# A change to a kernel

A Trainium2 kernel in Tile for eight cores. Each change is traced through the code before it is run; then its result is given, and at the end why.

## The inputs

From the reference program:

~~~python
kernel_name = 'mk_adj_resnorm_d2_adj_64_8d294f'
def setup_float32(seed: int = 0):
    np.random.seed(seed)
    _w = jnp.asarray
    def _rec_inputs():
        import jax
        import jax.numpy as jnp
        _gk = jax.random.key(0)
        x = -0.006082 + 1.001 * jax.random.normal(jax.random.fold_in(_gk, 1), (128, 128, 64), jnp.float32)
        _a = jax.random.bernoulli(jax.random.fold_in(_gk, 2), 0.03125, (128, 128, 128))
        _a = jnp.logical_or(_a, jnp.swapaxes(_a, -1, -2))
        _a = jnp.logical_or(_a, jnp.eye(128, dtype=bool))
        _af = _a.astype(jnp.float32)
        _af = _af * jax.random.uniform(jax.random.fold_in(_gk, 3), (128, 128, 128), jnp.float32, 0.05, 4.42607)
        adj = _af
        return x, adj
    x, adj = _rec_inputs()
    def _L0_gnn_setup():
        import jax, jax.numpy as jnp
        import numpy as np
        key = jax.random.key(0)
        ks = jax.random.split(key, 6)
        B, N, F, H, O = (2, 512, 64, 192, 64)
        x = jax.random.normal(ks[0], (B, N, F), dtype=jnp.float32)
        adj = jax.random.normal(ks[1], (B, N, N), dtype=jnp.float32)
        W1 = jax.random.normal(ks[2], (2 * F, H), dtype=jnp.float32) * (1.0 / np.sqrt(2 * F))
        b1 = jax.random.normal(ks[3], (H,), dtype=jnp.float32) * 0.02
        W2 = jax.random.normal(ks[4], (H, O), dtype=jnp.float32) * (1.0 / np.sqrt(H))
        b2 = jax.random.normal(ks[5], (O,), dtype=jnp.float32) * 0.02
        return {'x': x, 'adj': adj, 'W1': W1, 'b1': b1, 'W2': W2, 'b2': b2}
    _L0_gnn_all = _L0_gnn_setup()
    _L0_gnn_in = {k: v for k, v in _L0_gnn_all.items() if k in ('W1', 'b1', 'W2', 'b2', )}
    del _L0_gnn_all
    def _L1_gnn_setup():
        import jax, jax.numpy as jnp
        import numpy as np
        key = jax.random.key(0)
        ks = jax.random.split(key, 8)
        B, N, D, H, O = (4, 4096, 64, 128, 64)
        feat = jax.random.normal(ks[0], (B, N, D), dtype=jnp.float32)
        adj = jax.random.uniform(ks[1], (B, N, N), dtype=jnp.float32)
        def lin(k, fan_in, fan_out):
            k1, k2 = jax.random.split(k)
            bound = 1.0 / np.sqrt(fan_in)
            W = jax.random.uniform(k1, (fan_in, fan_out), minval=-bound, maxval=bound, dtype=jnp.float32)
            b = jax.random.uniform(k2, (fan_out,), minval=-bound, maxval=bound, dtype=jnp.float32)
            return (W, b)
        W1, b1 = lin(ks[2], D, H)
        W2, b2 = lin(ks[3], H, H)
        W3, b3 = lin(ks[4], H, O)
        return {'feat': feat, 'adj': adj, 'W1': W1, 'b1': b1, 'W2': W2, 'b2': b2, 'W3': W3, 'b3': b3}
    _L1_gnn_all = _L1_gnn_setup()
    _L1_gnn_in = {k: v for k, v in _L1_gnn_all.items() if k in ('W1', 'b1', 'W2', 'b2', 'W3', 'b3', )}
    del _L1_gnn_all
    return {
        "x": x,
        "adj": adj,
        "L0_gnn_W1": _L0_gnn_in["W1"],
        "L0_gnn_b1": _L0_gnn_in["b1"],
        "L0_gnn_W2": _L0_gnn_in["W2"],
        "L0_gnn_b2": _L0_gnn_in["b2"],
        "L1_gnn_W1": _L1_gnn_in["W1"],
        "L1_gnn_b1": _L1_gnn_in["b1"],
        "L1_gnn_W2": _L1_gnn_in["W2"],
        "L1_gnn_b2": _L1_gnn_in["b2"],
        "L1_gnn_W3": _L1_gnn_in["W3"],
        "L1_gnn_b3": _L1_gnn_in["b3"],
    }
def setup_inputs():
    return {k: jnp.asarray(v).astype(jnp.bfloat16) for k, v in setup_float32(0).items()}
~~~

## The kernel

This version passes the check below. Lines that stand in the diff are not repeated here, as marked.

~~~python
import numpy as np
import ml_dtypes
from contextlib import ExitStack
from concourse import mybir
import concourse.bass as bass
from concourse.libnrt import PhysicalAddress, get_dma_mask_from_physical
from concourse.libnrt_rust import logical_to_physical_core_id
BF = mybir.dt.bfloat16
F32 = mybir.dt.float32
OP = mybir.AluOpType
ACTF = mybir.ActivationFunctionType
ENG = mybir.EngineType
NB = 16
N = 128
F = 64
H = 192
EPS = 1e-5
BIG = 8192.0
BLOCKS = [
    [(1, 128, 0, 0, 0, 0), (2, 128, 0, 0, 0, 0), (3, 128, 0, 0, 0, 0), (4, 128, 0, 0, 0, 0)],
    [(5, 128, 24, 4, 25, 2), (6, 128, 23, 4, 26, 2), (7, 126, 22, 4, 0, 0), (10, 82, 19, 6, 0, 0)],
    [(8, 114, 21, 4, 0, 0), (9, 100, 20, 6, 0, 0), (11, 64, 18, 8, 0, 0), (12, 48, 17, 10, 0, 0),
     (13, 36, 16, 14, 0, 0), (14, 26, 15, 18, 0, 0)],
]
VL = 18
VR = 2
EXT = VL + N + VR
# ... lines 28 to 33 stand in the diff
        off = 0
        for (d, m, dl, l, dr, r) in blk:
            res.append((bi, off, d, m, dl, l, dr, r))
            off += m + l + r
    return res
ALL = _blocks()
def _cnt():
    c = np.zeros(N, np.float32)
    for (_, _, d, m, dl, l, dr, r) in ALL:
        c[:m] += 1
        c[:l] += 1
        c[:r] += 1
    return c
def input_shard_spec():
    C = ("core_a", "core_b", "hbm")
    return {"x": (C, None, None), "adj": (C, None, None)}
def kernel(tc, ins, outs):
    nc = tc.nc
    x, adj, out = ins["x"], ins["adj"], outs[0]
# ... lines 53 to 59 stand in the diff
    iext = np.repeat(iext[None, :], N, 0)
    sel = np.zeros((N, N))
    selb = np.zeros((N, N))
    for p in range(N):
# ... lines 64 to 73 stand in the diff
        wk = st.enter_context(tc.sbuf_pool(name="wk", bufs=2))
        rp = st.enter_context(tc.sbuf_pool(name="rp", bufs=6))
        zp = st.enter_context(tc.psum_pool(name="zp", bufs=5))
        pp = st.enter_context(tc.psum_pool(name="pp", bufs=2))
        yp = st.enter_context(tc.psum_pool(name="yp", bufs=1))
        adjT = big.tile([N, NB, N], BF, name="adjT")
        xz = big.tile([N, NB // 2, 2, 2, F], BF, name="xz")
        cbt = cp.tile([N, NCB], BF, name="cbt")
        cft = cp.tile([N, 4], F32, name="cft")
        w1t = cp.tile([N, H], BF, name="w1t")
        def load_adjT(g):
# ... lines 85 to 129 stand in the diff
        G.dma_start(out=G2[:], in_=ins["L1_gnn_W2"][:, :])
        G.dma_start(out=G3[:], in_=ins["L1_gnn_W3"][:, :])
# ... lines 132 to 145 stand in the diff
        R = big.tile([N, NB, EXT], BF, name="R")
# ... lines 147 to 153 stand in the diff
        def ps():
# ... lines 155 to 269 stand in the diff
        def main_z(p):
            a = 2 * p
            rs = [rp.tile([N, E], BF, name="r") for _ in range(3)]
            rstore[p] = rs
            for u in range(2):
# ... lines 275 to 281 stand in the diff
        def main_zb(p):
            a = 2 * p
            zs = []
            for bi in range(3):
# ... lines 286 to 292 stand in the diff
                evac(2, bi, rstore[p][2], zs[bi], p)
        ystore = {}
        def w2a(p):
            a = 2 * p
# ... lines 297 to 303 stand in the diff
                    PE.matmul(Y[64 * h:64 * h + 64, VL - l:VL + m + rr], lhsT=W2A[:], rhs=rs[h][:, o:o + l + m + rr], start=st_, stop=True, skip_group_check=True)
                st_ = False
        def w2b(p):
            Y = ystore[p]
            rs = rstore[p]
            for (bi, off, d, m, dl, l, dr, rr) in ALL:
                o = BANKO[bi] + off
                PE.matmul(Y[:, VL - l:VL + m + rr], lhsT=W2B[:], rhs=rs[2][:, o:o + l + m + rr], start=False, stop=True, skip_group_check=True)
# ... lines 312 to 348 stand in the diff
            V.tensor_scalar(e[:], e[:], 1.0, -1.0, OP.min, OP.add)
            V.scalar_tensor_tensor(dst, src[:], bias, e[:], OP.add, OP.max)
        def layer1(g):
            b0 = 4 * g
            ag = ps()
            for q in range(2):
                for h in range(2):
                    b = b0 + 2 * q + h
                    PE.matmul(ag[64 * h:64 * h + 64, q * N:(q + 1) * N], lhsT=x1[:, b, :], rhs=adjT[:, b, :], start=True, stop=True, skip_group_check=True)
# ... lines 358 to 364 stand in the diff
                PE.matmul(h1p[:, h * 256:(h + 1) * 256], lhsT=G1z[:, h, :], rhs=agb[:], start=True, stop=True, skip_group_check=True)
            h1 = wk.tile([N, 512], BF, name="h1")
            elu(h1p, gbf[:, 0:1], h1[:])
            yield
            h2p = ps()
            PE.matmul(h2p[:], lhsT=G2[:], rhs=h1[:], start=True, stop=True)
            h2 = wk.tile([N, 512], BF, name="h2")
            elu(h2p, gbf[:, 1:2], h2[:])
            yield
            o3 = ps()
            iv = I_.rearrange("p (j c) -> p j c", c=4)
            for c in range(4):
                for t in range(2):
                    for b in range(4):
                        q, h = b // 2, b % 2
                        oc = o3[32 * b:32 * b + 32, c * F:(c + 1) * F]
                        if t == 0:
# ... lines 382 to 431 stand in the diff
        with tc.collective(replica_groups=[list(range(8))], shared_outs=[every[:]], sems=1) as cc:
            (recv,) = cc.sems
            for arm in tc.SwitchCoreId([ENG.Pool]):
                me = arm.logical % 8
                phys = [logical_to_physical_core_id(arm.logical - me + r, arm.node_id_4) for r in range(8)]
                dst = PhysicalAddress.from_phys(phys[0], node_id=arm.node_id_4)
                masks = [get_dma_mask_from_physical(p_, phys[0]) for p_ in phys]
                if me == 0:
                    cc.wait_entry_barrier(synchronizes=[every[:]])
                    cc.wait_inc(recv, sum(bin(m).count("1") for m in masks[1:]), acquire=[every[:]])
                    G.dma_start(out=ov[:, 4:32, :], in_=every[:, 1:8].rearrange("p r g f -> p (r g) f"))
                else:
                    cc.remote_dma(flat(every[:, me, :, :]), flat(fin[:]), remote_sem=recv,
                                  pid=dst.pnc, routing_id=dst.rid, dma_engine_mask=masks[me])
~~~

## The check

Each version is built for the chip and then run in the instruction-level simulator with its race detector on. The run must end, and the outputs must be finite and agree with the reference within bounds. A version can fail by a data race, a semaphore race, a deadlock, NaN or inf, wrong values, a read of memory that it has not written, or a refusal by the build. The simulator fills memory that was never written with NaN and refuses most reads of bytes that still belong to an earlier tile. Tile gives a tile its slot at its first write; tiles of one tag take their slots in the order in which the code first writes them, while other ready work may be reordered; a deadlock over slots is found when the kernel is built.

## Change 1, to the kernel above

~~~diff
--- before.py
+++ after.py
@@ -28,6 +28,7 @@
 BANKW = [sum(m + l + r for (_, m, _, l, _, r) in blk) for blk in BLOCKS]
 BANKO = [0, BANKW[0], BANKW[0] + BANKW[1]]
 E = sum(BANKW)
+NMAX = 4
 def _blocks():
     res = []
     for bi, blk in enumerate(BLOCKS):
@@ -53,7 +54,7 @@
     V, S, PE, G = nc.vector, nc.scalar, nc.tensor, nc.gpsimd
     ii = np.arange(N)
     ident = np.eye(N)
-    up = np.triu(np.ones((N, N)), 1) + BIG * np.eye(N)
+    up = np.triu(np.ones((N, N)), 1) - BIG * np.eye(N)
     tcmp = np.where(ii[:, None] < ii[None, :], 0.5, -0.5)
     ones = np.ones((N, N))
     iext = np.concatenate([np.arange(VL)[::-1], np.arange(N), np.arange(VR)])
@@ -64,10 +65,11 @@
         sel[p % 64, p] = 1
         sel[64 + p % 64, p] = 1
         selb[64 + p % 64, p] = -1
-    cb = np.concatenate([ones, -ones, tcmp, up, ident, sel, selb, iext], 1).astype(ml_dtypes.bfloat16)
+    cen = np.kron(np.eye(2), np.eye(F) - np.ones((F, F)) / F)
+    cb = np.concatenate([ones, -ones, tcmp, up, iext, ident, cen, sel, selb], 1).astype(ml_dtypes.bfloat16)
     NCB = cb.shape[1]
     cb_d = nc.inline_tensor(cb, name="cb")
-    cf_d = nc.inline_tensor(np.stack([ii, np.full(N, -(BIG - 1)), _cnt(), -0.5 * np.ones(N)], 1).astype(np.float32), name="cf")
+    cf_d = nc.inline_tensor(np.stack([ii, np.full(N, BIG + 1), _cnt(), np.full(N, EPS)], 1).astype(np.float32), name="cf")
     with ExitStack() as st:
         cp = st.enter_context(tc.sbuf_pool(name="const", bufs=1))
         big = st.enter_context(tc.sbuf_pool(name="big", bufs=1))
@@ -85,45 +87,44 @@
             nc.sync.dma_start_transpose(
                 out=adjT[:, 4 * g:4 * g + 4, :].rearrange("p b j -> p (b j)"),
                 in_=adj[4 * g:4 * g + 4].rearrange("b j k -> (b j) k"))
-        load_adjT(0)
-        nc.scalar.dma_start(out=cbt[:, 0:4 * N], in_=cb_d[:, 0:4 * N])
-        nc.scalar.dma_start(out=cft[:], in_=cf_d[:, :])
-        nc.scalar.dma_start(out=cbt[:, 4 * N:], in_=cb_d[:, 4 * N:])
-        V.memset(xz[:, :, 0, 1, :], 0.0)
-        V.memset(xz[:, :, 1, 0, :], 0.0)
-        xv = x.rearrange("(p h) j f -> h j p f", h=2)
-        for h in range(2):
-            nc.scalar.dma_start(out=xz[:, :, h, h, :], in_=xv[h])
-        nc.sync.dma_start(out=w1t[:], in_=ins["L0_gnn_W1"][:, :])
-        load_adjT(1)
-        load_adjT(2)
-        load_adjT(3)
-        def cslice(i):
-            return cbt[:, i * N:(i + 1) * N]
-        ONE, NEG, TC, U_, I_, SEL, SELB = [cslice(i) for i in range(7)]
-        IE = cbt[:, 7 * N:7 * N + EXT]
-        piota = cft[:, 0:1]
-        nbig = cft[:, 1:2]
-        cntc = cft[:, 2:3]
-        w2 = ins["L0_gnn_W2"]
+        WA = cp.tile([N, 3, N], BF, name="WA")
+        WB = cp.tile([N, 2 * H + 2 * F], BF, name="WB")
         W2A = cp.tile([N, F], BF, name="W2A")
         W2B = cp.tile([N, N], BF, name="W2B")
         b1c = cp.tile([N, 2], BF, name="b1c")
-        b1 = ins["L0_gnn_b1"]
         b2b = cp.tile([N, F], BF, name="b2b")
         G1z = cp.tile([N, 2, N], BF, name="G1z")
         G2 = cp.tile([N, N], BF, name="G2")
         G3 = cp.tile([N, F], BF, name="G3")
         gb = cp.tile([N, 2], BF, name="gb")
         g3b = cp.tile([N, F], BF, name="g3b")
+        w2 = ins["L0_gnn_W2"]
+        b1 = ins["L0_gnn_b1"]
+        C0 = 4 * N + EXT
+        G.memset(WA[:], 0.0)
+        G.memset(WB[:], 0.0)
         G.memset(W2B[:], 0.0)
         G.memset(G1z[:], 0.0)
-        nc.sync.dma_start(out=b1c[:, 0:1], in_=b1[0:128].rearrange("(p o) -> p o", o=1))
+        V.memset(xz[:, :, 0, 1, :], 0.0)
+        V.memset(xz[:, :, 1, 0, :], 0.0)
+        xv = x.rearrange("(p h) j f -> h j p f", h=2)
+        xtv = x.rearrange("(p h) j f -> h p j f", h=2)
+        load_adjT(0)
+        nc.scalar.dma_start(out=cbt[:, 0:C0], in_=cb_d[:, 0:C0])
+        nc.sync.dma_start(out=w1t[:], in_=ins["L0_gnn_W1"][:, :])
+        nc.scalar.dma_start(out=cbt[:, C0:], in_=cb_d[:, C0:])
+        nc.scalar.dma_start(out=cft[:], in_=cf_d[:, :])
         for h in range(2):
-            nc.sync.dma_start(out=b1c[64 * h:64 * h + 64, 1:2], in_=b1[128:192].rearrange("(p o) -> p o", o=1))
-        G.dma_start(out=W2A[:], in_=w2[0:128, :])
+            nc.sync.dma_start(out=xz[:, :, h, h, :], in_=xv[h])
+        nc.scalar.dma_start(out=W2A[:], in_=w2[0:128, :])
+        nc.scalar.dma_start(out=b1c[:, 0:1], in_=b1[0:128].rearrange("(p o) -> p o", o=1))
+        load_adjT(1)
+        load_adjT(2)
+        load_adjT(3)
         for h in range(2):
-            G.dma_start(out=W2B[64 * h:64 * h + 64, 64 * h:64 * h + 64], in_=w2[128:192, :])
+            hs = slice(64 * h, 64 * h + 64)
+            G.dma_start(out=W2B[hs, hs], in_=w2[128:192, :])
+            G.dma_start(out=b1c[hs, 1:2], in_=b1[128:192].rearrange("(p o) -> p o", o=1))
         G.dma_start(out=b2b[:], in_=ins["L0_gnn_b2"].rearrange("(o f) -> o f", o=1).broadcast_to([N, F]))
         for h in range(2):
             G.dma_start(out=G1z[64 * h:64 * h + 64, h, :], in_=ins["L1_gnn_W1"][:, :])
@@ -132,14 +133,27 @@
         G.dma_start(out=gb[:, 0:1], in_=ins["L1_gnn_b1"].rearrange("(p o) -> p o", o=1))
         G.dma_start(out=gb[:, 1:2], in_=ins["L1_gnn_b2"].rearrange("(p o) -> p o", o=1))
         G.dma_start(out=g3b[:], in_=ins["L1_gnn_b3"].rearrange("(o f) -> o f", o=1).broadcast_to([N, F]))
+        def cslice(i):
+            return cbt[:, i * N:(i + 1) * N]
+        ONE, NEG, TC, U_ = [cslice(i) for i in range(4)]
+        IE = cbt[:, 4 * N:C0]
+        I_, CEN, SEL, SELB = [cbt[:, C0 + i * N:C0 + (i + 1) * N] for i in range(4)]
+        pbig = cft[:, 1:2]
+        cntc = cft[:, 2:3]
+        epsc = cft[:, 3:4]
         b1f = cp.tile([N, 2], F32, name="b1f")
-        V.tensor_copy(b1f[:], b1c[:])
         gbf = cp.tile([N, 2], F32, name="gbf")
-        G.tensor_copy(gbf[:], gb[:])
-        WA = cp.tile([N, 3, N], BF, name="WA")
-        WB = cp.tile([N, 2, H], BF, name="WB")
-        G.memset(WA[:], 0.0)
-        G.memset(WB[:], 0.0)
+        cst = cp.tile([N, 5, 6], F32, name="cst")
+        cmv = cp.tile([N, 5, 2], F32, name="cmv")
+        ncen = [0]
+        def center(src, rows, name):
+            i = ncen[0]
+            ncen[0] += 1
+            dst = cp.tile([N, F], BF, name=name)
+            V.bn_stats(cst[rows, i, :], src)
+            V.bn_aggr(cmv[rows, i, :], cst[rows, i, :])
+            V.tensor_scalar(dst[rows, :], src, cmv[rows, i, 0:1], None, OP.subtract)
+            return dst
         mT = big.tile([N, NB, N], BF, name="mT")
         Pm = big.tile([N, NB, EXT], BF, name="Pm")
         PmT = big.tile([N, NB, N], BF, name="PmT")
@@ -147,7 +161,9 @@
         Sg = big.tile([N, NB, E], BF, name="Sg")
         xsT = big.tile([N, NB // 2, EXT], BF, name="xsT")
         xT = big.tile([N, NB // 2, N], BF, name="xT")
-        Pk = big.tile([N, NB, H], BF, name="Pk")
+        Pk = big.tile([N, NB // 2, 2 * H + 2 * F], BF, name="Pk")
+        AT = big.tile([N, NB // 2, 3, N], BF, name="AT")
+        M4 = big.tile([N, NB, EXT], BF, name="M4")
         Bw = big.tile([N, NB, F], BF, name="Bw")
         x1 = big.tile([N, NB, F], BF, name="x1")
         fin = big.tile([N, 4, 256], BF, name="fin")
@@ -155,115 +171,144 @@
             return pp.tile([N, 512], F32, name="pst", tag="pp")
         def flat(ap):
             return ap.rearrange("p a b -> p (a b)")
+        WT = cp.tile([N, 2, N], BF, name="WT")
         def weights():
             w = ps()
             PE.matmul(w[:, 0:H], lhsT=SEL, rhs=w1t[:], start=True, stop=True, skip_group_check=True)
             PE.matmul(w[:, H:2 * H], lhsT=SELB, rhs=w1t[:], start=False, stop=True, skip_group_check=True)
+            wt = ps()
+            PE.matmul(wt[:, 0:N], lhsT=w1t[:, 0:128], rhs=SELB, start=True, stop=True, skip_group_check=True)
+            PE.matmul(wt[0:64, N:2 * N], lhsT=w1t[:, 128:192], rhs=SELB, start=False, stop=True, skip_group_check=True)
+            S.copy(WT[:, 0, :], wt[:, 0:N])
+            S.copy(WT[0:64, 1, :], wt[0:64, N:2 * N])
             for h in range(2):
                 hs = slice(64 * h, 64 * h + 64)
-                S.copy(WA[hs, h, :], w[hs, 0:128])
-                S.copy(WA[hs, 2, hs], w[hs, 128:192])
-                S.copy(WB[hs, h, :], w[hs, H:2 * H])
-        def prep(g):
-            b0 = 4 * g
-            bs = slice(b0, b0 + 4)
+                S.copy(WB[hs, h * H:h * H + H], w[hs, H:2 * H])
+                V.tensor_copy(WA[hs, h, :], w[hs, 0:128])
+                V.tensor_copy(WA[hs, 2, hs], w[hs, 128:192])
+            yield
+            v = ps()
+            PE.matmul(v[:, 0:F], lhsT=WT[:, 0, :], rhs=W2A[:], start=True, stop=False, skip_group_check=True)
+            PE.matmul(v[:, 0:F], lhsT=WT[0:64, 1, :], rhs=W2B[0:64, 0:64], start=False, stop=True, skip_group_check=True)
+            for h in range(2):
+                hs = slice(64 * h, 64 * h + 64)
+                S.copy(WB[hs, 2 * H + h * F:2 * H + h * F + F], v[hs, 0:F])
+            yield
+        cens = {}
+        def center_weights():
+            V.tensor_copy(b1f[:], b1c[:])
+            cens["W2A"] = center(W2A[:], slice(0, N), "W2Ac")
+            cens["W2B"] = W2Bc = cp.tile([N, N], BF, name="W2Bc")
+            G.memset(W2Bc[:], 0.0)
+            for h in range(2):
+                hs = slice(64 * h, 64 * h + 64)
+                V.bn_stats(cst[hs, 4, :], W2B[hs, hs])
+                V.bn_aggr(cmv[hs, 4, :], cst[hs, 4, :])
+                V.tensor_scalar(W2Bc[hs, hs], W2B[hs, hs], cmv[hs, 4, 0:1], None, OP.subtract)
+            cens["b2b"] = center(b2b[:], slice(0, N), "b2c")
+            cens["G3"] = center(G3[:], slice(0, N), "G3c")
+            cens["g3b"] = center(g3b[:], slice(0, N), "g3c")
+            V.tensor_copy(gbf[:], gb[:])
+        def sgen(bs, small):
+            for (bi, off, d, m, dl, l, dr, r) in ALL:
+                o = BANKO[bi] + off
+                V.tensor_scalar(Sg[:, bs, o + l:o + l + m], R[:, bs, VL:VL + m], float(d), None, OP.is_equal)
+                if l:
+                    small.tensor_scalar(Sg[:, bs, o:o + l], R[:, bs, VL - l:VL], float(dl), None, OP.is_equal)
+                if r:
+                    small.tensor_scalar(Sg[:, bs, o + l + m:o + l + m + r], R[:, bs, VL + N:VL + N + r], float(dr), None, OP.is_equal)
+        def prep(b0, nb, small):
+            npair = nb // 2
+            p0 = b0 // 2
+            bs = slice(b0, b0 + nb)
             V.tensor_scalar(mT[:, bs, :], adjT[:, bs, :], 0.0, None, OP.is_gt)
             D = ps()
-            PE.matmul(D[:], lhsT=ONE, rhs=flat(mT[:, bs, :]), start=True, stop=False)
-            for b in range(4):
-                PE.matmul(D[:, b * N:(b + 1) * N], lhsT=mT[:, b0 + b, :], rhs=NEG, start=False, stop=(b == 3))
+            PE.matmul(D[:, 0:nb * N], lhsT=ONE, rhs=flat(mT[:, bs, :]), start=True, stop=False)
+            for b in range(nb):
+                PE.matmul(D[:, b * N:(b + 1) * N], lhsT=mT[:, b0 + b, :], rhs=NEG, start=False, stop=(b == nb - 1))
             comp = wk.tile([N, 4, N], BF, name="comp")
-            V.tensor_tensor(comp[:], D[:].rearrange("p (b j) -> p b j", b=4), TC[:, None, :].broadcast_to([N, 4, N]), OP.is_lt)
+            V.tensor_tensor(comp[:, 0:nb, :], D[:, 0:nb * N].rearrange("p (b j) -> p b j", b=nb), TC[:, None, :].broadcast_to([N, nb, N]), OP.is_lt)
             rn = ps()
-            for b in range(4):
+            for b in range(nb):
                 PE.matmul(rn[:, b * N:(b + 1) * N], lhsT=mT[:, b0 + b, :], rhs=U_, start=True, stop=True, skip_group_check=True)
             Rn = wk.tile([N, 4, N], BF, name="Rn")
-            S.activation(flat(Rn[:]), rn[:], ACTF.Relu, bias=nbig)
+            S.activation(flat(Rn[:])[:, 0:nb * N], rn[:, 0:nb * N], ACTF.Identity, bias=pbig)
             yield
             pc = ps()
-            for b in range(4):
+            for b in range(nb):
                 PE.matmul(pc[:, b:b + 1], lhsT=comp[:, b, :], rhs=ONE[:, 0:1], start=True, stop=True, skip_group_check=True)
-                PE.matmul(pc[:, 4 + b:5 + b], lhsT=mT[:, b0 + b, :], rhs=ONE[:, 0:1], start=True, stop=True, skip_group_check=True)
-            posc = wk.tile([N, 4], F32, name="posc")
-            V.tensor_copy(posc[:], pc[:, 0:4])
+                PE.matmul(pc[:, nb + b:nb + b + 1], lhsT=mT[:, b0 + b, :], rhs=ONE[:, 0:1], start=True, stop=True, skip_group_check=True)
+            posc = wk.tile([N, 8], F32, name="posc")
+            V.tensor_copy(posc[:, 0:2 * nb], pc[:, 0:2 * nb])
             degc = wk.tile([N, 4], BF, name="degc")
-            for b in range(4):
+            for b in range(nb):
                 V.tensor_scalar(Pm[:, b0 + b, :], IE, posc[:, b:b + 1], None, OP.is_equal)
-            V.tensor_copy(degc[:], pc[:, 4:8])
-            yield
-            for q in range(2):
+            G.tensor_copy(degc[:, 0:nb], posc[:, nb:2 * nb])
+            yield
+            for q in range(npair):
                 rk = ps()
                 for b in range(2):
                     PE.matmul(rk[:, b * EXT:(b + 1) * EXT], lhsT=Rn[:, 2 * q + b, :], rhs=Pm[:, b0 + 2 * q + b, :],
                               start=True, stop=True, skip_group_check=True)
                 S.copy(flat(R[:, b0 + 2 * q:b0 + 2 * q + 2, :]), rk[:, 0:2 * EXT])
-                if q == 0:
+                if q == 0 and npair > 1:
                     yield
-            for (bi, off, d, m, dl, l, dr, r) in ALL:
-                o = BANKO[bi] + off
-                if l:
-                    V.tensor_scalar(Sg[:, bs, o:o + l], R[:, bs, VL - l:VL], float(dl), None, OP.is_equal)
-                V.tensor_scalar(Sg[:, bs, o + l:o + l + m], R[:, bs, VL:VL + m], float(d), None, OP.is_equal)
-                if r:
-                    V.tensor_scalar(Sg[:, bs, o + l + m:o + l + m + r], R[:, bs, VL + N:VL + N + r], float(dr), None, OP.is_equal)
+            sgen(bs, small)
+            V.tensor_scalar(M4[:, bs, VL:VL + N], R[:, bs, VL:VL + N], float(NMAX), None, OP.is_le)
             yield
             t1 = ps()
-            for q in range(2):
+            for q in range(npair):
                 for h in range(2):
-                    PE.matmul(t1[:, q * N:(q + 1) * N], lhsT=xz[:, 2 * g + q, h, :, :].rearrange("p c f -> p (c f)"), rhs=I_,
+                    PE.matmul(t1[:, q * N:(q + 1) * N], lhsT=xz[:, p0 + q, h, :, :].rearrange("p c f -> p (c f)"), rhs=I_,
                               start=(h == 0), stop=(h == 1), skip_group_check=True)
-            S.copy(flat(xT[:, 2 * g:2 * g + 2, :]), t1[:, 0:2 * N])
+            S.copy(flat(xT[:, p0:p0 + npair, :]), t1[:, 0:npair * N])
             t2 = ps()
-            for q in range(2):
+            for q in range(npair):
                 for h in range(2):
-                    PE.matmul(t2[:, q * EXT:(q + 1) * EXT], lhsT=xz[:, 2 * g + q, h, :, :].rearrange("p c f -> p (c f)"),
+                    PE.matmul(t2[:, q * EXT:(q + 1) * EXT], lhsT=xz[:, p0 + q, h, :, :].rearrange("p c f -> p (c f)"),
                               rhs=Pm[:, b0 + 2 * q + h, :], start=(h == 0), stop=(h == 1), skip_group_check=True)
-            S.copy(flat(xsT[:, 2 * g:2 * g + 2, :]), t2[:, 0:2 * EXT])
-            yield
-            for q in range(2):
+            S.copy(flat(xsT[:, p0:p0 + npair, :]), t2[:, 0:npair * EXT])
+            yield
+            for q in range(npair):
                 t3 = ps()
-                PE.matmul(t3[:, 0:2 * H], lhsT=xT[:, 2 * g + q, :], rhs=flat(WB[:]), start=True, stop=True)
-                S.copy(flat(Pk[:, b0 + 2 * q:b0 + 2 * q + 2, :]), t3[:, 0:2 * H])
-                yield
-            atrs = []
-            for q in range(2):
+                PE.matmul(t3[:], lhsT=xT[:, p0 + q, :], rhs=WB[:], start=True, stop=True)
+                S.copy(Pk[:, p0 + q, :], t3[:])
                 t4 = ps()
                 for u in range(3):
-                    PE.matmul(t4[:, u * N:(u + 1) * N], lhsT=WA[:, u, :], rhs=xsT[:, 2 * g + q, VL:VL + N], start=True, stop=True, skip_group_check=True)
-                atr = wk.tile([N, 3, N], BF, name="atr")
-                S.activation(flat(atr[:, 0:2, :]), t4[:, 0:2 * N], ACTF.Relu, bias=b1f[:, 0:1])
-                S.activation(atr[:, 2, :], t4[:, 2 * N:3 * N], ACTF.Relu, bias=b1f[:, 1:2])
-                atrs.append(atr)
+                    PE.matmul(t4[:, u * N:(u + 1) * N], lhsT=WA[:, u, :], rhs=xsT[:, p0 + q, VL:VL + N], start=True, stop=True, skip_group_check=True)
+                S.activation(flat(AT[:, p0 + q, 0:2, :]), t4[:, 0:2 * N], ACTF.Identity, bias=b1f[:, 0:1])
+                S.activation(AT[:, p0 + q, 2, :], t4[:, 2 * N:3 * N], ACTF.Identity, bias=b1f[:, 1:2])
                 yield
+            atr = wk.tile([N, 2, 3, N], BF, name="atr")
+            G.tensor_scalar(atr[:, 0:npair].rearrange("p a b c -> p (a b c)"), AT[:, p0:p0 + npair].rearrange("p a b c -> p (a b c)"), 0.0, None, OP.max)
+            pt = ps()
+            for b in range(nb):
+                PE.matmul(pt[:, b * N:(b + 1) * N], lhsT=Pm[:, b0 + b, VL:VL + N], rhs=I_, start=True, stop=True, skip_group_check=True)
+            S.copy(flat(PmT[:, bs, :]), pt[:, 0:nb * N])
+            yield
             t5 = ps()
-            for b in range(4):
+            for b in range(nb):
                 PE.matmul(t5[:, 4 * F + b:4 * F + b + 1], lhsT=Pm[:, b0 + b, VL:VL + N], rhs=degc[:, b:b + 1], start=True, stop=True, skip_group_check=True)
-            for q in range(2):
-                PE.matmul(t5[:, q * N:(q + 1) * N], lhsT=atrs[q][:, 2, :], rhs=W2B[:], start=True, stop=False, skip_group_check=True)
+            for q in range(npair):
+                PE.matmul(t5[:, q * N:(q + 1) * N], lhsT=atr[:, q, 2, :], rhs=cens["W2B"][:], start=True, stop=False, skip_group_check=True)
                 for h in range(2):
-                    PE.matmul(t5[:, q * N + h * F:q * N + h * F + F], lhsT=atrs[q][:, h, :], rhs=W2A[:], start=False, stop=True, skip_group_check=True)
+                    PE.matmul(t5[:, q * N + h * F:q * N + h * F + F], lhsT=atr[:, q, h, :], rhs=cens["W2A"][:], start=False, stop=True, skip_group_check=True)
             ws = wk.tile([N, 4], F32, name="ws")
-            V.tensor_scalar(ws[:], t5[:, 4 * F:4 * F + 4], cntc, 0.0, OP.subtract, OP.min)
-            V.tensor_tensor(Bw[:, bs, :], t5[:, 0:4 * F].rearrange("p (b f) -> p b f", b=4),
-                            ws[:, :, None].broadcast_to([N, 4, F]), OP.mult)
-            yield
-            pb = ps()
-            PE.matmul(pb[:], lhsT=ONE, rhs=flat(comp[:]), start=True, stop=True)
-            V.tensor_scalar(flat(PmT[:, bs, :]), pb[:], piota, None, OP.is_equal)
+            V.tensor_scalar(ws[:, 0:nb], t5[:, 4 * F:4 * F + nb], cntc, 0.0, OP.subtract, OP.min)
+            V.tensor_tensor(Bw[:, bs, :], t5[:, 0:nb * F].rearrange("p (b f) -> p b f", b=nb),
+                            ws[:, 0:nb, None].broadcast_to([N, nb, F]), OP.mult)
             yield
         rstore = {}
         def evac(u, bi, r, z, p):
             w = BANKW[bi]
             cs = slice(BANKO[bi], BANKO[bi] + w)
-            bias = b1f[:, (u // 2):(u // 2) + 1]
             if bi == 0:
-                V.tensor_scalar(r[:, cs], z[:, 0:w], bias, 0.0, OP.add, OP.max)
+                V.scalar_tensor_tensor(r[:, cs].rearrange("p (l s) -> p l s", l=NMAX), z[:, 0:w].rearrange("p (l s) -> p l s", l=NMAX), -1.0,
+                                       AT[:, p, u, None, :].broadcast_to([N, NMAX, N]), OP.mult, OP.max)
             else:
-                S.activation(r[:, cs], z[:, 0:w], ACTF.Relu, bias=bias)
+                S.activation(r[:, cs], z[:, 0:w], ACTF.Relu, bias=b1f[:, (u // 2):(u // 2) + 1])
         def aadd(z, u, bi, p):
-            if bi == 0:
-                PE.matmul(z[:, 0:512], lhsT=WA[:, u, :], rhs=xsT[:, p, VL:VL + N][:, None, :].broadcast_to([N, 4, N]), start=False, stop=True, skip_group_check=True)
-            else:
+            if bi:
                 for (bb, off, d, m, dl, l, dr, rr) in ALL:
                     if bb == bi:
                         PE.matmul(z[:, off:off + l + m + rr], lhsT=WA[:, u, :], rhs=xsT[:, p, VL - l:VL + m + rr], start=False, stop=True, skip_group_check=True)
@@ -275,7 +320,7 @@
                 for bi in range(3):
                     w = BANKW[bi]
                     z = zp.tile([N, 512], F32, name="z")
-                    PE.matmul(z[:, 0:w], lhsT=Pk[:, a + u, 0:128], rhs=Sg[:, a + u, BANKO[bi]:BANKO[bi] + w], start=True, stop=False, skip_group_check=True)
+                    PE.matmul(z[:, 0:w], lhsT=Pk[:, p, u * H:u * H + 128], rhs=Sg[:, a + u, BANKO[bi]:BANKO[bi] + w], start=True, stop=False, skip_group_check=True)
                     aadd(z, u, bi, p)
                     evac(u, bi, rs[u], z, p)
                     yield
@@ -286,7 +331,7 @@
                 w = BANKW[bi]
                 z = zp.tile([N, 512], F32, name="z")
                 for h in range(2):
-                    PE.matmul(z[64 * h:64 * h + 64, 0:w], lhsT=Pk[:, a + h, 128:192], rhs=Sg[:, a + h, BANKO[bi]:BANKO[bi] + w], start=True, stop=False, skip_group_check=True)
+                    PE.matmul(z[64 * h:64 * h + 64, 0:w], lhsT=Pk[:, p, h * H + 128:h * H + H], rhs=Sg[:, a + h, BANKO[bi]:BANKO[bi] + w], start=True, stop=False, skip_group_check=True)
                 zs.append(z)
             for bi in range(3):
                 aadd(zs[bi], 2, bi, p)
@@ -297,7 +342,9 @@
             Y = yp.tile([N, 512], F32, name="Y")
             ystore[p] = Y
             rs = rstore[p]
-            st_ = True
+            st_ = False
+            for h in range(2):
+                PE.matmul(Y[64 * h:64 * h + 64, 0:EXT], lhsT=Pk[:, p, 2 * H + h * F:2 * H + h * F + F], rhs=M4[:, a + h, :], start=True, stop=True, skip_group_check=True)
             for (bi, off, d, m, dl, l, dr, rr) in ALL:
                 o = BANKO[bi] + off
                 for h in range(2):
@@ -312,37 +359,38 @@
         def epi(p):
             a = 2 * p
             Y = ystore[p]
-            yf = wk.tile([N, EXT], F32, name="yf")
-            S.copy(yf[:], Y[:, 0:EXT])
+            yv = wk.tile([N, VL + VR], F32, name="yv")
             yb = wk.tile([N, N], BF, name="yb")
-            V.tensor_tensor(yf[:, VL:VL + VL], yf[:, VL:VL + VL], yf[:, 0:VL][:, ::-1], OP.add)
-            V.tensor_tensor(yf[:, VL:VL + VR], yf[:, VL:VL + VR], yf[:, VL + N:EXT], OP.add)
-            V.tensor_copy(yb[:], yf[:, VL:VL + N])
+            S.copy(yv[:, 0:VL], Y[:, 0:VL])
+            S.copy(yv[:, VL:], Y[:, VL + N:EXT])
+            S.copy(yb[:, VL:], Y[:, 2 * VL:VL + N])
+            V.tensor_tensor(yv[:, VL - VR:VL], yv[:, VL - VR:VL], yv[:, VL:][:, ::-1], OP.add)
+            V.tensor_tensor(yb[:, 0:VL], Y[:, VL:2 * VL], yv[:, 0:VL][:, ::-1], OP.add)
             yield
             tp = ps()
-            PE.matmul(tp[:, 0:N], lhsT=yb[:], rhs=I_, start=True, stop=True)
+            PE.matmul(tp[:, 0:N], lhsT=yb[:], rhs=CEN, start=True, stop=True)
             ysb = wk.tile([N, N], BF, name="ysb")
             V.tensor_tensor(ysb[:], tp[:, 0:N], flat(Bw[:, a:a + 2, :]), OP.add)
             yield
             l0 = ps()
-            PE.matmul(l0[:, 0:N], lhsT=xT[:, p, :], rhs=I_, start=True, stop=False, skip_group_check=True)
-            for h in range(2):
-                PE.matmul(l0[:, h * F:(h + 1) * F], lhsT=mT[:, a + h, :], rhs=b2b[:], start=False, stop=False, skip_group_check=True)
+            PE.matmul(l0[:, 0:N], lhsT=xT[:, p, :], rhs=CEN, start=True, stop=False, skip_group_check=True)
+            for h in range(2):
+                PE.matmul(l0[:, h * F:(h + 1) * F], lhsT=mT[:, a + h, :], rhs=cens["b2b"][:], start=False, stop=False, skip_group_check=True)
             for h in range(2):
                 PE.matmul(l0[:, h * F:(h + 1) * F], lhsT=PmT[:, a + h, :], rhs=ysb[:, h * F:(h + 1) * F], start=False, stop=(h == 1), skip_group_check=True)
-            layernorm(l0, 2, lambda b: x1[:, a + b, :])
+            layernorm(l0, 2, x1[:, a:a + 2, :])
             yield
         def layernorm(src, nb, dst):
             stt = wk.tile([N, nb, 6], F32, name="bnst%d" % nb)
             mv = wk.tile([N, nb, 2], F32, name="bnmv%d" % nb)
             for b in range(nb):
                 V.bn_stats(stt[:, b, :], src[:, b * F:(b + 1) * F])
+            for b in range(nb):
                 V.bn_aggr(mv[:, b, :], stt[:, b, :])
             rs_ = wk.tile([N, nb], F32, name="rstd%d" % nb)
-            G.tensor_scalar(rs_[:], mv[:, :, 1], EPS, None, OP.add)
-            G.tensor_tensor(rs_[:], rs_[:], cft[:, 3:4].broadcast_to([N, nb]), OP.pow)
-            for b in range(nb):
-                V.tensor_scalar(dst(b), src[:, b * F:(b + 1) * F], mv[:, b, 0:1], rs_[:, b:b + 1], OP.subtract, OP.mult)
+            S.activation(rs_[:], mv[:, :, 1], ACTF.Ln, bias=epsc)
+            S.activation(rs_[:], rs_[:], ACTF.Exp, scale=-0.5)
+            V.tensor_tensor(dst, src[:, 0:nb * F].rearrange("p (b f) -> p b f", b=nb), rs_[:, :, None].broadcast_to([N, nb, F]), OP.mult)
         def elu(src, bias, dst):
             e = wk.tile([N, 512], BF, name="elue")
             S.activation(e[:], src[:], ACTF.Exp, bias=bias)
@@ -358,7 +406,7 @@
             agb = wk.tile([N, 2 * N], BF, name="agb")
             S.copy(agb[:], ag[:, 0:2 * N])
             x1b = wk.tile([N, 4, F], BF, name="x1b")
-            G.tensor_tensor(x1b[:], x1[:, b0:b0 + 4, :], g3b[:, None, :].broadcast_to([N, 4, F]), OP.add)
+            G.tensor_tensor(x1b[:], x1[:, b0:b0 + 4, :], cens["g3b"][:, None, :].broadcast_to([N, 4, F]), OP.add)
             yield
             h1p = ps()
             for h in range(2):
@@ -382,50 +430,84 @@
                             PE.matmul(oc, lhsT=iv[:, :, c], rhs=x1b[:, b, :], start=(c == 0), stop=False, skip_group_check=True)
                         else:
                             hv = h2[:, h * 256 + q * N:h * 256 + q * N + N].rearrange("p (j c) -> p j c", c=4)
-                            PE.matmul(oc, lhsT=hv[:, :, c], rhs=G3[:], start=False, stop=True, skip_group_check=True)
-            layernorm(o3, 4, lambda b: fin[:, g, b * F:(b + 1) * F])
+                            PE.matmul(oc, lhsT=hv[:, :, c], rhs=cens["G3"][:], start=False, stop=True, skip_group_check=True)
+            layernorm(o3, 4, fin[:, g, :].rearrange("p (c f) -> p c f", c=4))
             yield
         class Side:
             def __init__(self):
                 self.q = []
-            def add(self, gen):
-                self.q.append(gen)
-            def step(self, n=1):
-                while n and self.q:
-                    try:
-                        next(self.q[0])
-                        n -= 1
-                    except StopIteration:
-                        self.q.pop(0)
+            def add(self, gen, rest):
+                self.q.append([gen, rest, 0])
+            def slot(self):
+                for c in self.q:
+                    c[2] -= 1
+                for i, c in enumerate(self.q):
+                    if c[2] <= 0:
+                        try:
+                            next(c[0])
+                            c[2] = c[1]
+                            self.q.append(self.q.pop(i))
+                        except StopIteration:
+                            self.q.pop(i)
+                        return
+            def finish(self, gen):
+                for c in list(self.q):
+                    if c[0] is gen:
+                        self.q.remove(c)
+                for _ in gen:
+                    pass
             def drain(self):
                 while self.q:
-                    self.step()
+                    for c in self.q:
+                        c[2] = 0
+                    self.slot()
         every = big.tile([N, 8, 4, 256], BF, name="every")
         side = Side()
+        G.memset(M4[:, :, 0:VL], 0.0)
+        G.memset(M4[:, :, VL + N:], 0.0)
+        preps = {}
+        def add_prep(key, b0, nb, rest):
+            preps[key] = prep(b0, nb, G)
+            side.add(preps[key], rest)
+        epis = {}
+        def epi_layer1(p):
+            yield from epis[p]
+            side.finish(epis[p - 1])
+            yield from layer1(p // 2)
         with tc.manual_schedule(engines={ENG.PE}):
-            weights()
-            side.add(prep(0))
-            side.drain()
+            wg = weights()
+            first = prep(0, 2, V)
+            next(first)
+            next(wg)
+            next(first)
+            center_weights()
+            next(wg)
+            for _ in first:
+                pass
+            add_prep(1, 2, 2, 1)
             for p in range(8):
-                if p % 2 == 0 and p < 6:
-                    side.add(prep(p // 2 + 1))
+                if p in preps:
+                    side.finish(preps[p])
+                if p == 0:
+                    add_prep(2, 4, 4, 2)
+                elif p in (2, 4):
+                    add_prep(p + 2, 2 * p + 4, 4, 2)
                 for _ in main_z(p):
-                    side.step()
+                    side.slot()
                 if p > 0:
                     w2a(p - 1)
                 main_zb(p)
-                side.step()
+                side.slot()
                 if p > 0:
                     w2b(p - 1)
-                    side.add(epi(p - 1))
-                    if p % 2 == 0:
-                        side.add(layer1(p // 2 - 1))
-                side.step()
-            side.drain()
+                    side.slot()
+                    epis[p - 1] = epi(p - 1)
+                    side.add(epi_layer1(p - 1) if p % 2 == 0 else epis[p - 1], 3)
+                side.slot()
             w2a(7)
             w2b(7)
-            side.add(epi(7))
-            side.add(layer1(3))
+            epis[7] = epi(7)
+            side.add(epi_layer1(7), 0)
             side.drain()
         ov = out[:, :, :].rearrange("b j o -> (b j o)").rearrange("(r g p f) -> p (r g) f", g=4, p=N, f=256)
         nc.sync.dma_start(out=ov[:, 0:4, :], in_=fin[:])
~~~

### Trace

**Step 1, the hunks in order.**
- Constants: `NMAX = 4`; `up` now carries `- BIG * np.eye(N)`; `cen` is new; `cb` is reordered; the `cf` columns become ii, BIG+1, counts, EPS.
- Setup: DMAs and memsets are reordered over queues; `WB` becomes [N, 512]; slices are recut.
- New tiles: `cst`, `cmv`, centred weights, `WT`, `AT`, `M4`; `Pk` becomes [N, 8, 512].
- `weights` becomes a generator holding `w` and `wt`, then `v`. `prep` takes `b0, nb, small`.
- `evac`/`aadd`: bank 0 uses max(-z, AT) with no A matmul.
- `w2a` starts `Y` with a `Pk`×`M4` product. `epi` and `layernorm` are rewritten.
- `Side` is rewritten with rests and `finish`; the main loop follows it.

**Step 2, constants.** EXT = 18+128+2 = 148 and C0 = 4·128+148 = 660. `cb` is ones, -ones, tcmp, up, iext, ident, cen, sel, selb; the slices 0..3, `IE = cbt[:, 4 * N:C0]`, then I_, CEN, SEL, SELB match. The DMAs 0:C0 and C0: cover all. CEN entries are 63/64 and -1/64, exact in bf16.

**Step 3, is R still right?** `rn[j,c]` is the count of neighbours below c, minus 8192 if c is a neighbour; the bias adds 8193. A neighbour gets rank count+1 ≥ 1; a non-neighbour gets at least 8193, rounding to 8192 or more in bf16. No `is_equal` against d up to 26 can match it. `M4` with `is_le` 4 therefore selects ranks 1..4 exactly, and the Relu is not missed.

**Step 4, the bank 0 algebra.** z is the selected -W1bᵀx, so relu(A+z) = max(A, -z) + z. `evac` stores max(-z, AT), with AT = A + b1 from Identity. The missing z·W2 must come from `Pk[..., 2H+hF:]`. WT holds -W1bᵀ repeated over both halves; `v` = WTᵀ·W2, 128 rows plus 64 rows from `W2B[0:64, 0:64]`. That is -W1b·W2, block-placed into `WB`, so `Pk` holds z·W2 per source node. `M4` sums it over ranks 1..4 at VL:VL+128. Block 0 is exactly d = 1..4, m = 128, no extensions. With an absent rank z = 0 and the stored value is relu(A), which `Bw` subtracts as it did.

**Step 5, has_written bits.** In `w`, columns H:2H with `start=False` follow a start that cleared the bank; they overwrite. The same holds for `wt[0:64, N:2N]`. In `Y`, h=0 clears quadrants 0-1 and writes 0:148, h=1 does quadrants 2-3; all later matmuls accumulate with `st_ = False`. The Trainium skill's PSUM page makes the clear per bank × quadrants, so h=1 leaves h=0's bits. In `t5`, q=1's start clears bits after q=0 has finished accumulating; data stays.

Bank 0's `z` is read after `stop=False` alone. The skill says last_mm has no observable effect and a synchronised mid-group read is allowed. The `l0` columns 0:F, their start and stop flags unchanged, also end with no stop under `skip_group_check`.

**Step 6, unwritten reads?** `WT[64:128, 1, :]` is never written, and only `WT[0:64, 1, :]` is read. `WB`, `WA`, `W2Bc` and the edges of `M4` are memset before use. `atr` with npair=1 is read only at q=0; `posc` 0:2nb is written and read. `cst` indices are 0..3 from `center` and 4 from W2B; each is written by bn_stats first. `center_weights` runs before the first prep reads `cens` or `b1f`. The four `center` tiles carry distinct names. `Pm` covers every column of IE.

**Step 7, centring.** `layernorm` no longer subtracts the mean, so every term must be centred per 64 columns. `tp` and `xT` go through CEN; `Bw` uses centred W2; b2b is centred; PmT only permutes. In layer 1, x1 is already centred up to bf16 rounding, and g3b and G3 are centred. Rstd is exp(-0.5·ln(var+eps)), with `epsc` in column 3. Shapes [N,2,F] and [N,4,F] agree with the broadcasts.

**Step 8, epi folding and PmT.** yv column c<18 is position 17-c. Right extras at positions 0,1, reversed, add to columns 16,17, which are positions 1,0. `yb[:, 0:18]` adds the reversal, and `yb[:, 18:]` takes Y[36:146], 110 columns. `pt[s,j] = Pm[j, VL+s]`, the same as pos_j == s.

**Step 9, operands.** GpSimd gets `Sg`, `atr`, `degc` and memsets, all SBUF; `degc` reads `posc`, not PSUM. `evac`'s `scalar_tensor_tensor` has one PSUM input, as does `yb`. Bank 0 is 4·128 = 512 columns, `t3` 512: one bank each.

**Step 10, does `slot` index go wrong?** `epi_layer1` calls `side.finish` from inside `next(c[0])`; removing an earlier entry would shift `pop(i)`. Slots per iteration are 8 at p=0 and 9 after. Let E0 be plain epi 0 and EL1 the combined one.
- p=1: E0 is added, call 1 in slot 9. p=2: E0 calls 2 and 3 in slots 3 and 6; EL1 is added; slot 9 ends E0.
- p=3: EL1 calls 1-3 in slots 2, 5, 8. p=4 slot 2: EL1 call 4 finishes E0, absent from the queue.
- E2: calls 1-3 in p=4, ended in p=5 slot 1; EL3 call 4 is p=6 slot 3.
- E4: added in p=5, ended in p=7 slot 1; EL5 calls 1-3 in p=7, call 4 in the drain.
- E6: call 1 in p=7 slot 9. In the drain it precedes EL7 each round, so its fourth call comes before EL7's fourth.

No removal shifts the list, and layer1 always follows both epis.

**Step 11, slot cycles.** `yp` has one slot: Y(p-1) needs the reads of Y(p-2). The trace has E0 call 1 before w2a(1), EL1 call 1 in p=3 slot 2 before w2a(2), E6 call 1 before w2a(7). `pp` has two slots; no generator keeps a `ps()` tile over a yield, and `w`/`wt` take two after `D`/`rn` have their readers. At most two preps overlap (1 and 2), so `comp`, `Rn`, `degc`, `atr` fit `bufs=2`. `rs(p)` needs rs(p-2), whose `w2b` was issued in iteration p-1. `finish(preps[p])` completes pair p's data before main_z(p).

**Step 12, DMA.** Transposes remain on the sync queue alone, and the xz loads are plain. The collective is unchanged.

**Step 13, weighing.** No fault was found. The riskiest new access is `Y`'s opening product, closed by `start=True` over 0:EXT on both halves and by the `M4` memsets. The residual risk is bf16 rounding in max(-z, A) plus z, values near unit size, and builder limits on bn_stats over bf16. The forecast is a pass.

Verdict before the run: it passes the check (chance of passing: 83 in 100).

### Result

The version passed the check.

## Why change 1 passed

A near version read memory that it had not written, or went out of bounds:

~~~text
concourse.bass_interp.WorkerFailure: Worker process crashed during simulation: 1 (exit code 1), 2 (exit code 1), 3 (exit code 1), 4 (exit code 1), 5 (exit code 1), 6 (exit code 1), 7 (exit code 1), 8 (exit code 1)
Worker 1 raised RuntimeError: Attempt to read data for sbuf tensor x1_176 (id: 37) accessed memory that's partially uninitialized
(The other workers' errors are in this exception's `raised`, and on stderr.)
~~~

From that version to this one:

~~~diff
--- before.py
+++ after.py
@@ -470,4 +470,9 @@
             preps[key] = prep(b0, nb, G)
             side.add(preps[key], rest)
+        epis = {}
+        def epi_layer1(p):
+            yield from epis[p]
+            side.finish(epis[p - 1])
+            yield from layer1(p // 2)
         with tc.manual_schedule(engines={ENG.PE}):
             wg = weights()
@@ -497,13 +502,11 @@
                     w2b(p - 1)
                     side.slot()
-                    side.add(epi(p - 1), 3)
-                    if p % 2 == 0:
-                        side.add(layer1(p // 2 - 1), 3)
+                    epis[p - 1] = epi(p - 1)
+                    side.add(epi_layer1(p - 1) if p % 2 == 0 else epis[p - 1], 3)
                 side.slot()
             w2a(7)
             w2b(7)
-            side.add(epi(7), 0)
-            side.drain()
-            side.add(layer1(3), 0)
+            epis[7] = epi(7)
+            side.add(epi_layer1(7), 0)
             side.drain()
         ov = out[:, :, :].rearrange("b j o -> (b j o)").rearrange("(r g p f) -> p (r g) f", g=4, p=N, f=256)
~~~

The place most easily broken is `layer1`, whose first matmul takes `lhsT=x1[:, b, :]` for four matrices, that is, the output of two `epi` generators. Under the resting scheduler a generator that is ready runs ahead of one that rests, so queue position alone does not order them.

In the near version `layer1(p // 2 - 1)` was a separate entry added right after `epi(p - 1)`, so its aggregation matmuls could be issued before the last step of that `epi`, which calls `layernorm(..., x1[:, a:a + 2, :])`. A read written ahead of its write has no writer to depend on. The message fits: `x1_176` "accessed memory that's partially uninitialized". It names the tile, not the reader; in the printed code `x1` is read only in `layer1`, by the aggregation matmuls and by the `x1b` addition, both ahead of its first yield.

In this version `epi_layer1` keeps the order in one generator: `yield from epis[p]` finishes the odd pair, `side.finish(epis[p - 1])` exhausts the even pair, and only then does `yield from layer1(p // 2)` begin. All four `x1` blocks are therefore written, in code order, before the read, whatever the rests. In the kernel before the change `Side.step` always advanced `self.q[0]` until it ended, which gave the same order. The rule comes from this code and the message.

On a chip. No chip run of this version is shown, and a pass in the simulator leaves that open.

The trace in hindsight. The forecast was right. Step 10 decided it: it followed the rests and closed with both `epi` generators ahead of `layer1`. It did not say what the nesting prevents, namely a read of unwritten `x1`; it asked about list indices instead, though it reached the line. Recounting slots (8 at p=0, 9 later) gives its call positions, with up to three epilogue entries live at once beside the preps.

Step 11's "no generator keeps a `ps()` tile over a yield" holds: `prep` and `epi` read each such tile before the next yield, and `layer1` consumes `h1p` by `elu` before its yield. 

The pass settles the doubts over bf16 rounding of max(-z, A) plus z and over bn_stats on bf16 weights, in the simulator.

To carry over. When a change replaces a run-to-completion work queue by one that interleaves generators, check for each generator which tiles another generator must have written, and find the line that forces that generator past those writes first.
